# A change to a kernel

A Trainium2 kernel in raw Bass. Each change is traced through the code before it is run; then its result is given, and at the end why.

## The inputs

From the reference program:

~~~python
kernel_name = 'mk_macaron_d1_jaxref_r8_19df3a'
~~~

The reference program's inputs, by name, type and shape:

~~~text
L0_attn_x: float32 [2, 1024, 256]
L0_attn_Wq: float32 [256, 256]
L0_attn_Wk: float32 [256, 256]
L0_attn_Wv: float32 [256, 256]
L0_attn_Wo: float32 [256, 256]
L0_attn_Wg1: float32 [256, 16]
L0_attn_Wg2: float32 [16, 256]
L0_attn_norm_weight: float32 [256]
L0_ffn_gate_weight: float32 [32, 256]
L0_ffn_w1: float32 [32, 128, 256]
L0_ffn_w2: float32 [32, 256, 128]
L0_ffn_w3: float32 [32, 128, 256]
L0_ffn_sw1: float32 [256, 256]
L0_ffn_sw2: float32 [256, 256]
L0_ffn_sw3: float32 [256, 256]
~~~

## The kernel

This version passes the check below. Parts that the changes do not touch are left out, as marked.

~~~python
import numpy as np
import concourse.bass as bass
from concourse import mybir
from contextlib import ExitStack
F32 = mybir.dt.float32
F16 = mybir.dt.float16
I32 = mybir.dt.int32
ALU = mybir.AluOpType
ACT = mybir.ActivationFunctionType
AX = mybir.AxisListType
P = 128
B, N, H = 2, 1024, 256
T = B * N
NT = T // P
KC = H // P
E, I = 32, 128
# ... lines 17 to 21 left out
CH = N // P
# ... lines 23 to 32 left out
def constant_layout():
    parts = [("ident", P), ("before", P), ("iota", P), ("token", NT), ("rank0", NT), ("block", P),
             ("head", HC), ("decay_k", HEADS), ("decay_c", KC), ("decay_q", KC * P), ("cos", CH * HD), ("sin", CH * HD), ("decay", HEADS * P)]
# ... lines 36 to 46 left out
def hold(eng, sem, value, held):
    wait(eng, sem, value)
    eng.sem_inc(held, 1)
class Chain:
# ... lines 51 to 56 left out
    def loop(self, turns, steps, body, start=0):
        before = self.n
        with self.eng.Fori(start, start + turns) as it:
            self.n, self.k = it * steps + (before - start * steps), 0
            body(it)
            assert self.k == steps, (self.k, steps)
        self.n = before + turns * steps
def program(nc, x_in, w13_in, w2_in, gate_in, sw13_in, sw2_in, wqkv_in, wg2_in, wo_in, nw_in,
            const_in, out, table, y_table):
    ctx = ExitStack()
    with ctx:
# ... lines 68 to 97 left out
        s_held = sem("s_held")
# ... lines 99 to 121 left out
        def statistics(dve, ch, i, st, mv, s_var):
            ch(nc.vector.bn_stats(st[:, :], x[:, bass.ds(i * H, H)]))
            dve.sem_inc(s_held, 1)
            nc.vector.bn_aggr(mv, st[:, :]).then_inc(s_var, 1)
        def inverse_root(chp, out, value, width, eps, ready):
            chp(nc.gpsimd.tensor_tensor(out, value, eps, ALU.add))
# ... lines 128 to 143 left out
        def route(f, sem, slots, combine, group):
            with ExitStack() as mem:
# ... lines 146 to 183 left out
                with nc.Block() as block:
# ... lines 185 to 205 left out
                    def _(pool):
# ... lines 207 to 216 left out
                        for it in range(T // TB):
# ... lines 218 to 220 left out
                            for u in range(4):
                                i = it * 4 + u
                                wait(pool, s_yc, i + 1)
                                nc.gpsimd.tensor_tensor(x[:, i * H:(i + 1) * H], x[:, i * H:(i + 1) * H],
                                                        ys[u % 2][:, :], ALU.add).then_inc(s_xa, 1)
# ... lines 226 to 270 left out
                    def _(dve):
# ... lines 272 to 291 left out
                        nc.vector.tensor_copy(before16[:, :], c("before"))
# ... lines 293 to 302 left out
                        ch(nc.vector.tensor_reduce(red[:, :], v3(sc[:, :], E), AX.X, ALU.add))
                        ch(nc.vector.reciprocal(red[:, :], red[:, :]))
                        ch(nc.vector.tensor_tensor(v3(sc[:, :], E), v3(sc[:, :], E), wide(red[:, :], E), ALU.mult))
                        def scales():
                            wait(dve, s_sum, 1)
                            ch(nc.vector.tensor_reduce(total[:, :], bPos[:, 0:NG], AX.X, ALU.add))
                            ch(nc.vector.tensor_scalar(exponent[:, :], total[:, :].bitcast(I32), 24, None,
                                                       ALU.arith_shift_right))
                            nc.vector.tensor_scalar(w_scale[:, :], exponent[:, :], -2.0 ** 23, 204 * 2.0 ** 23,
                                                    ALU.mult, ALU.add).then_inc(s_scale, 1)
                            ch(nc.vector.tensor_scalar(h_scale[:, :], exponent[:, :], 2.0 ** 23, 39 * 2.0 ** 23,
                                                       ALU.mult, ALU.add))
# ... lines 315 to 320 left out
                        def choose(mask, val, n, k):
                            v, m, a, b = v3(val, n), v3(mask, n), t1[:, 0:NT * n], t2[:, 0:NT * n]
# ... lines 323 to 328 left out
                            ch(nc.vector.tensor_reduce(red[:, :], m, AX.X, ALU.add))
                            ch(nc.vector.tensor_tensor_scan(b, ones[:, 0:NT * n], a, 0.0, ALU.mult, ALU.add))
                            ch(nc.vector.tensor_reduce(red2[:, :], v3(a, n), AX.X, ALU.add))
                            ch(nc.vector.tensor_tensor(red2[:, :], v3(b, n)[:, :, n - 1], red2[:, :], ALU.subtract))
                            ch(nc.vector.tensor_tensor(red2[:, :], red2[:, :], red[:, :], ALU.subtract))
                            ch(nc.vector.tensor_scalar(red2[:, :], red2[:, :], float(k), None, ALU.add))
                            ch(nc.vector.tensor_tensor(v3(b, n), v3(b, n), wide(red2[:, :], n), ALU.is_le))
                            ch(nc.vector.tensor_tensor(a, a, b, ALU.mult))
                            ch(nc.vector.tensor_tensor(mask, mask, a, ALU.add))
# ... lines 338 to 341 left out
                        ch(nc.vector.tensor_scalar(start[:, :], bPos[:, G16:G16 + NG], float(P - 1), None, ALU.add))
# ... lines 343 to 345 left out
                        ch(nc.vector.tensor_tensor_scan(end[:, :], ones[:, 0:NG], start[:, :], 0.0, ALU.mult, ALU.add))
                        ch(nc.vector.tensor_tensor(start[:, :], end[:, :], start[:, :], ALU.subtract))
                        ch(nc.vector.tensor_scalar(start[:, :], start[:, :], float(P), None, ALU.mult))
                        ch(nc.vector.tensor_tensor(v3(slot[:, :], NG), v3(bPos[:, 0:G16], NG),
                                                   start[:, :].unsqueeze(1).broadcast_to([P, NT, NG]), ALU.add))
                        ch(nc.vector.tensor_tensor_scan(t1[:, 0:G16], ones[:, 0:G16], gm[:, :], 0.0, ALU.mult, ALU.add))
                        ch(nc.vector.tensor_tensor(v3(t1[:, 0:G16], NG), v3(t1[:, 0:G16], NG),
                                                   wide(c("rank0"), NG), ALU.subtract))
                        for k in range(TOPG):
# ... lines 355 to 357 left out
                            ch(nc.vector.tensor_reduce(v3(slot3[:, :], TOPG)[:, :, k], v3(t2[:, 0:G16], NG),
                                                       AX.X, ALU.add))
# ... lines 360 to 394 left out
                        ch(nc.vector.tensor_reduce(t1[:, 0:ST], cm, AX.X, ALU.add))
# ... lines 396 to 400 left out
                        ch(nc.vector.tensor_reduce(red[:, :], v3(wts[:, :], E), AX.X, ALU.add))
                        ch(nc.vector.tensor_scalar(red[:, :], red[:, :], 1e-20, None, ALU.add))
# ... lines 403 to 499 left out
        def experts(f, sem, slots, group):
            with ExitStack() as mem:
# ... lines 502 to 518 left out
                with nc.Block() as block:
                    @block.gpsimd
                    def _(pool):
                        with pool.Fori(0, ST // (2 * R)) as it:
                            for w in range(2):
# ... lines 524 to 526 left out
                                for u in range(R):
                                    hold(pool, s_free, it * 2 * R + w * R + u + 1, s_held)
# ... lines 529 to 533 left out
                    def _(pe):
# ... lines 535 to 572 left out
                        def step(t, u, q, mid=True, out=True, ahead=True):
                            if ahead:
                                transpose_in(t + 1, (u + 1) % R, q + (u == R - 1))
                            up(t, u)
                            if mid:
                                transpose_mid(t - 1, u - 1)
                            if out:
                                down(t - 2, u - 2)
                        transpose_in(0, 0, 0)
                        wait(pe, s_big, SHIFT * 16)
                        for t in range(R):
                            step(t, t, 0, t > 0, t > 1)
                        with pe.Fori(1, ST // R - 1) as it:
                            for u in range(R):
                                step(it * R + u, u, it)
                        for u in range(R):
                            step(ST - R + u, u, ST // R - 1, ahead=(u < R - 1))
# ... lines 590 to 593 left out
                    def _(act):
# ... lines 595 to 599 left out
                        def step(t, u, yq, out=True, tile=True, ahead=True):
                            if tile and ahead:
                                copy_in(t + 1, u + 1)
                            if tile:
                                wait(act, s_h, t + 1)
                                wait(act, s_g, t + 1)
                                nc.scalar.activation(s1[u % 2][:, :], bH1[u % 2][:, :], ACT.Silu,
                                                     scale=h_scale[:, :].bitcast(F32)).then_inc(s_s, 1)
                            if out:
                                wait(act, s_yp, t - 1)
                                wait(act, s_yst[(u - 2) % R], yq * 16 + 16)
                                nc.scalar.copy(y[(u - 2) % R][:, :], bY[:, 0:H]).then_inc(s_y, 1)
                        copy_in(0, 0)
                        for t in range(R):
                            step(t, t, 0, t > 1)
                        with act.Fori(1, ST // R - 1) as it:
                            for u in range(R):
                                step(it * R + u, u, it - (u < 2))
                        for u in range(R):
                            step(ST - R + u, u, ST // R - 1 - (u < 2), ahead=u < R - 1)
                        step(ST, 0, ST // R - 1, tile=False)
                        step(ST + 1, 1, ST // R - 1, tile=False)
                    @block.vector
                    def _(dve):
# ... lines 624 to 648 left out
                        def step(t, u, ahead=True, mid=True):
                            if ahead:
                                low_in(t + 1, u + 1)
                            product(t, u)
                            if mid:
                                copy_mid(t - 1, u - 1)
                        low_in(0, 0)
                        for t in range(R):
                            step(t, t, mid=t > 0)
                        with dve.Fori(1, ST // R - 1) as it:
                            for u in range(R):
                                step(it * R + u, u)
                        for u in range(R):
                            step(ST - R + u, u, ahead=u < R - 1)
# ... lines 663 to 665 left out
                        for u in range(R):
                            sp.sem_inc(s_yst[u], 16)
                        with sp.Fori(0, ST // R) as it:
                            for u in range(R):
                                wait(sp, s_y, it * R + u + 2)
                                sp.dma_start(y_table[bass.ds((it * R + u) * P, P), :], y[u][:, :]
                                             ).then_inc(s_yst[u], 16)
                        for u in range(R):
                            wait(sp, s_yst[u], ST // R * 16 + 16)
        def gather_back(combine):
            f = 1
            def sem(name):
                return ctx.enter_context(nc.semaphore(name))
            with ExitStack() as mem:
                rows = [mem.enter_context(nc.sbuf_tensor(f"back{u}_{f}", [P, H], F32)) for u in range(2 * TOPG)]
                window = [mem.enter_context(nc.sbuf_tensor(f"bwin{u}_{f}", [P, TOPG], I32)) for u in range(2)]
                s_win, s_add, s_out = sem("b_win"), sem("b_add"), sem("s_out")
                s_rows = [sem(f"b_rows{u}") for u in range(2)]
                with nc.Block() as block:
                    @block.gpsimd
                    def _(pool):
                        with pool.Fori(0, NT // 2) as it:
                            for u in range(2):
                                wait(pool, s_add, it * 2 + u + 1)
                                nc.gpsimd.tensor_copy(window[u][:, :], combine[:, bass.ds((it * 2 + u) * TOPG, TOPG)]
                                                      ).then_inc(s_win, 1)
                                hold(pool, s_win, it * 2 + u + 1, s_held)
                                for k in range(TOPG):
                                    pool.indirect_dma_start(
                                        out=rows[u * TOPG + k][:, :], out_offset=None, in_=y_table,
                                        in_offset=bass.IndirectOffsetOnAxis(ap=window[u][:, k:k + 1], axis=0)
                                    ).then_inc(s_rows[u], 16)
                    @block.vector
                    def _(dve):
                        dve.sem_inc(s_add, 2)
                        def body(it):
                            for u in range(2):
                                xs = x[:, bass.ds((it * 2 + u) * H, H)]
                                wait(dve, s_rows[u], (it + 1) * TOPG * 16)
                                for k in range(TOPG):
                                    ch(nc.vector.tensor_tensor(xs, xs, rows[u * TOPG + k][:, :], ALU.add))
                                dve.sem_inc(s_add, 1)
                        ch.loop(NT // 2, 2 * TOPG, body)
                    @block.sync
                    def _(sp):
                        with sp.Fori(0, NT) as i:
                            wait(sp, s_add, i + 3)
                            sp.dma_start(out[bass.ds(i * P, P), :], x[:, bass.ds(i * H, H)]).then_inc(s_out, 16)
                        wait(sp, s_out, NT * 16)
        def attention(combine):
            with ExitStack() as mem:
                def sb(name, shape, dt=F32):
                    return mem.enter_context(nc.sbuf_tensor(f"{name}_a", shape, dt))
                def pair(name, width, rows=P):
                    return [sb(f"{name}{b}", [rows, width]) for b in range(B)]
                def sem(name):
                    return ctx.enter_context(nc.semaphore(f"a_{name}"))
                st2, mv2, rstd2 = pair("st2_", 6), pair("mv2_", 2), pair("rstd2_", 1)
                st, mv, rstd, window = pair("st", 6), pair("mv", 2), pair("rstd", 1), [
                    mem.enter_context(nc.sbuf_tensor(f"awin{b}", [P, TOPG], I32)) for b in range(B)]
                back = [pair(f"back{k}_", H) for k in range(TOPG)]
                xn, xt, sig, v, g1 = pair("xn", H), pair("xt", H), sb("sig", [P, 2 * H]), pair("v", H), sb("g1", [HEADS, P])
                xg, qk, swap, rot, kd = pair("xg", H), pair("qk", 2 * H), pair("swap", 2 * H), pair("rot", 2 * H), pair("kd", H)
                qT, kT, qd, qx = pair("qT", H), pair("kT", H), pair("qd", H), sb("qx", [P, HEADS * P])
                score, state, outer = pair("score", HEADS * P), pair("state", H), sb("outer", [P, H])
                ms, rs, oT = pair("ms", HEADS), pair("rs", HEADS), pair("oT", H)
                s_var, s_rstd, s_var2, s_rstd2 = (sem(n) for n in ("var", "rstd", "var2", "rstd2"))
                s_win, s_add = sem("win"), sem("add")
                s_back = [sem(f"back{b}") for b in range(B)]
                (xn_ok, tx_ok, xt_ok, proj_ok, pv_ok, sig_ok, v_ok, qx_ok, gate_ok, sg_ok, qk_ok, cos_ok, swap_ok, rot_ok, kd_ok, tt_ok,
                 qt_ok, qd_ok, sp_ok, sm_ok, o_ok, u_ok, ms_ok, rs_ok, xg_ok, ot_ok, oa_ok, wo_ok, xa_ok) = (
                    sem(n) for n in ("xn tx xt proj pv sig v qx gate sg qk cos swap rot kd tt qt qd sp sm o u ms rs xg ot "
                                     "oa wo xa").split())
                bXT, bQK, bV, bGate, bTT, bS, bO = bank[0], bank[1], bank[2], bank[3], bank[4], bank[5:7], bank[7]
                def heads(ap):
                    return ap.rearrange("p (h d) -> p h d", d=HD)
                HEADS_AT = (0, 2, 1, 3)
                def run(stages, loop):
                    def step(n, b):
                        for stage, ahead in stages:
# ... lines 746 to 755 stand in the diff
                    def _(pe):
                        def loop(first, end, body):
                            with pe.Fori(first, end) as n:
                                body(n)
                        for s, k in ((tx_ok, 2), (proj_ok, 2), (pv_ok, 2), (gate_ok, 2), (tt_ok, 2), (o_ok, 2), (ot_ok, 2), (wo_ok, 2)):
                            pe.sem_inc(s, k)
                        def transpose_x(n, b, j):
                            wait(pe, xn_ok, j + 1)
                            wait(pe, xt_ok, j + 1)
                            wait(pe, oa_ok, j + 1)
                            for k in range(KC):
                                last = nc.tensor.transpose(bXT[:, k * P:(k + 1) * P], xn[b][:, k * P:(k + 1) * P], ident)
                            last.then_inc(tx_ok, 1)
                        def project_qk(n, b, j):
                            wait(pe, xt_ok, j + 2)
                            wait(pe, qk_ok, j + 2)
                            for k in range(KC):
                                last = nc.tensor.matmul(bQK[:, :], xt[b][:, k * P:(k + 1) * P],
                                                        wqkv[:, k * QKV:k * QKV + 2 * H],
                                                        start=(k == 0), stop=(k == KC - 1))
                            last.then_inc(proj_ok, 1)
                        def project_v(n, b, j):
                            wait(pe, v_ok, j + 1)
                            for k in range(KC):
                                nc.tensor.matmul(bV[:, 0:H], xt[b][:, k * P:(k + 1) * P],
                                                 wqkv[:, k * QKV + 2 * H:k * QKV + 3 * H],
                                                 start=(k == 0), stop=(k == KC - 1))
                            for k in range(KC):
                                last = nc.tensor.matmul(bV[0:HEADS, H:H + P], wqkv[:, k * QKV + 3 * H:(k + 1) * QKV],
                                                        xt[b][:, k * P:(k + 1) * P], start=(k == 0), stop=(k == KC - 1))
                            last.then_inc(pv_ok, 1)
                        def gate_out(n, b, j):
                            wait(pe, v_ok, j + 2)
                            wait(pe, sg_ok, j + 1)
                            wait(pe, xa_ok, j + 1)
                            nc.tensor.matmul(bGate[:, 0:H], g1[:, :], wg2[:, :], start=True, stop=True
                                             ).then_inc(gate_ok, 1)
                        def transpose_qk(n, b, j):
                            wait(pe, rot_ok, j + 3)
                            wait(pe, qt_ok, j + 1)
                            for k in range(2 * KC):
                                last = nc.tensor.transpose(bTT[:, k * P:(k + 1) * P], rot[b][:, k * P:(k + 1) * P], ident)
                            last.then_inc(tt_ok, 1)
                        def scores(p):
                            def stage(n, b, j):
                                wait(pe, qx_ok, j * 2 + p // 2 + 1)
                                wait(pe, sm_ok, j * 4 + p + 1)
                                r = HEADS_AT[p]
                                k = r * 4 // HC
                                nc.tensor.matmul(bS[p % 2][:, :], kT[b][:, k * P:(k + 1) * P],
                                                 qx[:, r * 4 * P:(r + 1) * 4 * P], start=True, stop=True
                                                 ).then_inc(sp_ok, 1)
                            return stage
                        def before(n, b, j):
                            wait(pe, qd_ok, j + 3)
                            wait(pe, u_ok, j + 2)
                            for k in range(KC):
                                nc.tensor.matmul(bO[:, H + k * P:H + (k + 1) * P], qd[b][:, k * P:(k + 1) * P],
                                                 state[b][:, k * P:(k + 1) * P], start=(k == 0), stop=False,
                                                 skip_group_check=True)
                        def within(p):
                            def stage(n, b, j):
                                wait(pe, sm_ok, j * 4 + 3 + p)
                                for h in range(HEADS_AT[p] * 4, HEADS_AT[p] * 4 + 4):
                                    nc.tensor.matmul(bO[:, H + h * HD:H + (h + 1) * HD],
                                                     score[b][:, h * P:(h + 1) * P],
                                                     v[b][:, h * HD:(h + 1) * HD], start=False,
                                                     stop=(h == HEADS - 1), skip_group_check=True)
                            return stage
                        def update(n, b, j):
                            wait(pe, kd_ok, j + 3)
                            for k in range(KC):
                                last = nc.tensor.matmul(bO[:, k * P:(k + 1) * P], kd[b][:, k * P:(k + 1) * P],
                                                        v[b][:, k * P:(k + 1) * P], start=True, stop=True)
                            last.then_inc(o_ok, 1)
                        def transpose_o(n, b, j):
                            wait(pe, xg_ok, j + 1)
                            wait(pe, oa_ok, j + 3)
                            wait(pe, xt_ok, last_of(j + 4, NT + 1))
                            for k in range(KC):
                                last = nc.tensor.transpose(bXT[:, k * P:(k + 1) * P], xg[b][:, k * P:(k + 1) * P], ident)
                            last.then_inc(ot_ok, 1)
                        def project_o(n, b, j):
                            wait(pe, oa_ok, j + 4)
                            wait(pe, sg_ok, last_of(j + 4, NT + 1))
                            for k in range(KC):
                                last = nc.tensor.matmul(bGate[:, 0:H], oT[b][:, k * P:(k + 1) * P], wo[:, k * H:(k + 1) * H],
                                                        start=(k == 0), stop=(k == KC - 1))
                            last.then_inc(wo_ok, 1)
                        run([(project_qk, 0), (scores(0), -1), (scores(1), -1), (project_v, 0), (scores(2), -1),
                             (gate_out, 0), (transpose_o, -2), (before, -1), (within(0), -1), (scores(3), -1),
                             (within(1), -1), (transpose_x, 1), (project_o, -2), (within(2), -1), (transpose_qk, 0),
                             (within(3), -1), (update, -1)], loop)
                    @block.scalar
                    def _(act):
                        def loop(first, end, body):
                            with act.Fori(first, end) as n:
                                body(n)
                        for s, k in ((xt_ok, 1), (sig_ok, 1), (v_ok, 1), (sg_ok, 1), (qt_ok, 1), (oa_ok, 3)):
                            act.sem_inc(s, k)
                        def copy_xt(n, b, j):
                            wait(act, tx_ok, j + 3)
                            wait(act, pv_ok, j + 1)
                            nc.scalar.copy(xt[b][:, :], bXT[:, 0:H]).then_inc(xt_ok, 1)
                        def sigmoid_qk(n, b, j):
                            wait(act, proj_ok, j + 3)
                            wait(act, qk_ok, j + 2)
                            nc.scalar.activation(sig[:, :], bQK[:, :], ACT.Sigmoid).then_inc(sig_ok, 1)
                        def copy_v(n, b, j):
                            wait(act, pv_ok, j + 3)
                            wait(act, o_ok, j + 1)
                            wait(act, gate_ok, j + 2)
                            nc.scalar.copy(g1[:, :], bV[0:HEADS, H:H + P])
                            nc.scalar.copy(v[b][:, :], bV[:, 0:H]).then_inc(v_ok, 1)
                        def sigmoid_gate(n, b, j):
                            wait(act, gate_ok, j + 3)
                            wait(act, ot_ok, j + 1)
                            nc.scalar.activation(xg[b][:, :], bGate[:, 0:H], ACT.Sigmoid).then_inc(sg_ok, 1)
                        def copy_qk(n, b, j):
                            wait(act, tt_ok, j + 3)
                            wait(act, o_ok, j + 1)
                            wait(act, qd_ok, j + 1)
                            nc.scalar.copy(kT[b][:, :], bTT[:, H:2 * H])
                            wait(act, sp_ok, j * 4)
                            for h in range(HC):
                                last = nc.scalar.activation(
                                    qx[:, :].rearrange("p (k h t) -> p k h t", k=KC, h=HC)[:, :, h, :],
                                    bTT[:, 0:H].rearrange("p (k t) -> p k t", k=KC), ACT.Copy, scale=c("head", h, h + 1))
                                if h % 4 == 3:
                                    last.then_inc(qx_ok, 1)
                            nc.scalar.copy(qT[b][:, :], bTT[:, 0:H]).then_inc(qt_ok, 1)
                        def copy_ot(n, b, j):
                            wait(act, ot_ok, j + 3)
                            wait(act, wo_ok, j + 1)
                            for k in range(KC):
                                last = nc.scalar.activation(oT[b][:, k * P:(k + 1) * P], bXT[:, k * P:(k + 1) * P],
                                                            ACT.Copy, scale=nw[:, k:k + 1])
                            last.then_inc(oa_ok, 1)
# ... lines 894 to 900 stand in the diff
                            nc.gpsimd.tensor_copy(window[b][:, :], combine[:, bass.ds((n + b * CH) * TOPG, TOPG)]
                                                  ).then_inc(s_win, 1)
                            hold(pool, s_win, j + 1, s_held)
                            for k in range(TOPG):
                                pool.indirect_dma_start(
                                    out=back[k][b][:, :], out_offset=None, in_=y_table,
                                    in_offset=bass.IndirectOffsetOnAxis(ap=window[b][:, k:k + 1], axis=0)
                                ).then_inc(s_back[b], 16)
                        def rstd_x(n, b, j):
                            wait(pool, s_var, j + 1)
                            inverse_root(chp, rstd[b][:, :], mv[b][:, 1:2], 1, eps_ln[:, :], s_rstd)
                        def swapped(n, b, j):
                            wait(pool, qk_ok, j + 3)
                            hold(pool, rot_ok, j + 1, s_held)
                            for a in range(2):
                                o, i = a * HD // 2, (1 - a) * HD // 2
                                s = const[:, bass.ds(n * HD + (CONST["sin"][0] + o), HD // 2)]
                                last = nc.gpsimd.tensor_tensor(
                                    heads(swap[b][:, :])[:, :, o:o + HD // 2], heads(qk[b][:, :])[:, :, i:i + HD // 2],
                                    s.unsqueeze(1).broadcast_to([P, 2 * HEADS, HD // 2]), ALU.mult)
                            last.then_inc(swap_ok, 1)
                        def decayed_k(n, b, j):
                            wait(pool, rot_ok, j + 3)
                            wait(pool, o_ok, j + 1)
                            nc.gpsimd.tensor_tensor(heads(kd[b][:, :]), heads(rot[b][:, H:2 * H]),
                                                    c("decay_k").unsqueeze(2).broadcast_to([P, HEADS, HD]), ALU.mult
                                                    ).then_inc(kd_ok, 1)
                        def decayed_q(n, b, j):
                            wait(pool, qt_ok, j + 2)
                            wait(pool, o_ok, j + 1)
                            nc.gpsimd.tensor_tensor(qd[b][:, :], qT[b][:, :], c("decay_q"), ALU.mult).then_inc(qd_ok, 1)
                        def rstd_next(n, b, j):
                            wait(pool, s_var2, j + 1)
                            chp(nc.gpsimd.tensor_tensor(rstd2[b][:, :], mv2[b][:, 1:2], eps_ln[:, :], ALU.add))
                            pool.sem_inc(s_held, 1)
                            nc.gpsimd.tensor_tensor(rstds[:, bass.ds(n + b * CH, 1)], rstd2[b][:, :], half[:, 0:1],
                                                    ALU.pow).then_inc(s_rstd2, 1)
                        def rms(n, b, j):
# ... lines 939 to 945 stand in the diff
                        for s, k in ((qk_ok, 2), (rot_ok, 2), (sm_ok, 2), (u_ok, 2), (xa_ok, 3)):
                            dve.sem_inc(s, k)
                        for b in range(B):
                            ch(nc.vector.memset(state[b][:, :], 0.0))
                        dve.sem_inc(s_add, 2)
                        def add_rows(n, b, j):
                            i = n + b * CH
                            xs = x[:, bass.ds(i * H, H)]
                            wait(dve, s_back[b], (n + 1) * TOPG * 16)
                            for k in range(TOPG):
                                ch(nc.vector.tensor_tensor(xs, xs, back[k][b][:, :], ALU.add))
                            dve.sem_inc(s_add, 1)
                            statistics(dve, ch, i, st[b], mv[b][:, :], s_var)
                        def norm(n, b, j):
                            wait(dve, tx_ok, j + 1)
                            wait(dve, s_rstd, j + 1)
                            normalise(xn[b][:, :], n + b * CH, mv[b][:, 0:1], rstd[b][:, :]).then_inc(xn_ok, 1)
                        def silu(n, b, j):
                            wait(dve, sig_ok, j + 2)
                            wait(dve, swap_ok, j + 1)
                            nc.vector.tensor_tensor(qk[b][:, :], sig[:, :], bQK[:, :], ALU.mult).then_inc(qk_ok, 1)
                        def cosine(n, b, j):
                            wait(dve, tt_ok, j + 1)
                            wait(dve, kd_ok, j + 1)
                            wait(dve, qk_ok, j + 3)
                            cos = const[:, bass.ds(n * HD + CONST["cos"][0], HD)]
                            nc.vector.tensor_tensor(heads(rot[b][:, :]), heads(qk[b][:, :]),
                                                    cos.unsqueeze(1).broadcast_to([P, 2 * HEADS, HD]), ALU.mult
                                                    ).then_inc(cos_ok, 1)
                        def rotate(n, b, j):
                            wait(dve, cos_ok, j + 1)
                            wait(dve, swap_ok, j + 3)
                            nc.vector.tensor_tensor(rot[b][:, :], rot[b][:, :], swap[b][:, :], ALU.add).then_inc(rot_ok, 1)
                        def decay_scores(p):
                            def stage(n, b, j):
                                r = HEADS_AT[p]
                                if p == 0:
                                    wait(dve, o_ok, j + 1)
                                wait(dve, sp_ok, j * 4 + p + 1)
                                nc.vector.tensor_tensor(score[b][:, r * 4 * P:(r + 1) * 4 * P], bS[p % 2][:, :],
                                                        c("decay", r * 4 * P, (r + 1) * 4 * P), ALU.mult
                                                        ).then_inc(sm_ok, 1)
                            return stage
                        def gated(n, b, j):
                            wait(dve, o_ok, j + 3)
                            wait(dve, sg_ok, j + 2)
                            nc.vector.tensor_tensor(outer[:, :].rearrange("p (k c) -> p k c", k=KC),
                                                    bO[:, 0:H].rearrange("p (k c) -> p k c", k=KC),
                                                    c("block").unsqueeze(1).broadcast_to([P, KC, P]), ALU.mult)
                            ch(nc.vector.tensor_tensor(xg[b][:, :], xg[b][:, :], bO[:, H:2 * H], ALU.mult))
                            for k in range(KC):
                                s = state[b][:, k * P:(k + 1) * P]
                                nc.vector.scalar_tensor_tensor(s, s, c("decay_c", k, k + 1), outer[:, k * P:(k + 1) * P],
                                                               ALU.mult, ALU.add).then_inc(ch.sem, 1)
                            ch.n, ch.k = ch.n + KC, ch.k + KC
                            wait(dve, ch.sem, ch.n)
                            ch(nc.vector.scalar_tensor_tensor(outer[:, :], xg[b][:, :], 1.0 / HD, xg[b][:, :],
                                                              ALU.mult, ALU.mult))
                            dve.sem_inc(u_ok, 1)
                            nc.vector.tensor_reduce(ms[b][:, :], heads(outer[:, :]), AX.X, ALU.add).then_inc(ms_ok, 1)
                        def scale_heads(n, b, j):
                            wait(dve, rs_ok, j + 1)
                            nc.vector.tensor_tensor(heads(xg[b][:, :]), heads(xg[b][:, :]),
                                                    rs[b][:, :].unsqueeze(2).broadcast_to([P, HEADS, HD]), ALU.mult
                                                    ).then_inc(xg_ok, 1)
                        def add(n, b, j):
# ... lines 1012 to 1025 stand in the diff
def constants():
    p = np.arange(P)
    head = np.arange(KC)[:, None] * (P // HD) + p[None, :] // HD
    slope = (2.0 ** (-8.0 * (np.arange(HEADS) + 1.0) / HEADS))
    half = HD // 2
    theta = (10000.0 ** (-2.0 * np.arange(half) / HD)).astype(np.float32)
    angle = (np.arange(N, dtype=np.float32)[:, None] * theta[None, :]).astype(np.float64)
    cos, sin = (f(angle).reshape(CH, P, half).transpose(1, 0, 2) for f in (np.cos, np.sin))
    gap = p[None, :] - p[:, None]
    decay = np.stack([np.where(gap >= 0, np.exp(-slope[h] * np.maximum(gap, 0)), 0.0)
                      for h in range(HEADS)], 1)
    values = {
        "ident": np.eye(P), "before": (p[:, None] < p[None, :]), "iota": np.tile(p, (P, 1)),
        "token": p[:, None] + P * np.arange(NT)[None, :],
        "rank0": np.tile(TOPG * np.arange(NT) + 1, (P, 1)),
        "block": p[:, None] // HD == p[None, :] // HD,
        "head": p[:, None] // HD == np.arange(HC)[None, :],
        "decay_k": np.exp(-slope[None, :] * (P - 1.0 - p[:, None])),
        "decay_c": np.exp(-slope[head] * P).T,
        "decay_q": np.exp(-slope[head][:, :, None] * (p + 1.0)).transpose(1, 0, 2).reshape(P, -1),
        "cos": np.concatenate([cos, cos], 2).reshape(P, -1),
        "sin": np.concatenate([-sin, sin], 2).reshape(P, -1),
        "decay": decay.reshape(P, -1),
    }
    out = np.concatenate([np.asarray(values[name], np.float32) for name in CONST], 1)
    assert out.shape == (P, CONST_W)
    return np.ascontiguousarray(out)
def kernel(**inputs):
    import concourse.bacc as bacc
    from concourse.bass_utils import run_bass_kernel_spmd
    a = {k.split("_", 2)[2]: np.asarray(v) for k, v in inputs.items()}
    def rows(m, chunks):
        return m.reshape(chunks, P, -1).transpose(1, 0, 2).reshape(P, -1)
    w13 = np.stack([a["w1"], a["w3"]]).reshape(2, NG, EG, I, KC, P).transpose(5, 1, 4, 0, 2, 3)
    arrays = {
        "x": a["x"].reshape(T, H),
        "w13": w13.reshape(P, -1),
        "w2": a["w2"].transpose(2, 0, 1).reshape(I, -1),
        "gate": rows(a["gate_weight"].T, KC),
        "sw13": rows(np.concatenate([a["sw1"].T, a["sw3"].T], 1), KC),
        "sw2": rows(a["sw2"].T, KS),
        "wqkv": rows(np.concatenate([a["Wq"], a["Wk"], a["Wv"], a["Wg1"]], 1), KC),
        "wg2": a["Wg2"],
        "wo": rows(a["Wo"], KC),
        "nw": rows(a["norm_weight"][:, None], KC),
        "const": constants(),
    }
    arrays = {k: np.ascontiguousarray(v) for k, v in arrays.items()}
    nc = bacc.Bacc("TRN2", target_bir_lowering=False, num_devices=1)
    args = [nc.dram_tensor("in_" + k, v.shape, F32, kind="ExternalInput").ap() for k, v in arrays.items()]
    args.append(nc.dram_tensor("out_x", (T, H), F32, kind="ExternalOutput").ap())
    args.append(nc.dram_tensor("token_table", (T, ROW), F32, kind="Internal").ap())
    args.append(nc.dram_tensor("slot_table", (ST * P, H), F32, kind="Internal").ap())
    program(nc, *args)
    result = run_bass_kernel_spmd(nc, [{"in_" + k: v for k, v in arrays.items()}], core_ids=[0])
    return result.results[0]["out_x"].reshape(B, N, H)
~~~

## The check

Each version is built for the chip and then run in the instruction-level simulator with its race detector on. The run must end, and the outputs must be finite and agree with the reference within bounds. A version can fail by a data race, a semaphore race, a deadlock, NaN or inf, wrong values, a read of memory that it has not written, or a refusal by the build. The simulator fills memory that was never written with NaN and refuses most reads of bytes that still belong to an earlier tile.

## Change 1, to the kernel above

~~~diff
--- before.py
+++ after.py
@@ -746,10 +746,10 @@
                             m, c = n + (b + ahead) // B, (b + ahead) % B
                             if not isinstance(m, int) or 0 <= m < CH:
                                 stage(m, c, m * B + c)
-                    for j in range(-3, B):
+                    for j in range(-3, 2 * B):
                         step(j // B, j % B)
-                    loop(1, CH - 2, lambda n: [step(n, b) for b in range(B)])
-                    for j in range((CH - 2) * B, NT + 2):
+                    loop(2, CH - 2, lambda n: [step(n, b) for b in range(B)])
+                    for j in range((CH - 2) * B, NT + 3):
                         step(j // B, j % B)
                 with nc.Block() as block:
                     @block.tensor
@@ -894,7 +894,7 @@
                         run([(copy_qk, -1), (sigmoid_qk, 0), (copy_v, 0), (sigmoid_gate, 0), (copy_ot, -2), (copy_xt, 1)], loop)
                     @block.gpsimd
                     def _(pool):
-                        for s in (swap_ok, kd_ok, qd_ok):
+                        for s in (swap_ok, kd_ok, qd_ok, s_rstd2):
                             pool.sem_inc(s, 2)
                         def gather_rows(n, b, j):
                             hold(pool, s_add, j + 1, s_held)
@@ -939,7 +939,7 @@
                             wait(pool, ms_ok, j + 1)
                             inverse_root(chp, rs[b][:, :], ms[b][:, :], HEADS, eps_rms[:, :], rs_ok)
                         run([(decayed_q, -1), (swapped, 0), (gather_rows, 3), (decayed_k, 0), (rstd_x, 2), (rms, -1),
-                             (rstd_next, -2)],
+                             (rstd_next, -3)],
                             lambda first, end, body: chp.loop(end - first, 3 * B, body, first))
                     @block.vector
                     def _(dve):
@@ -1012,14 +1012,16 @@
                             wait(dve, wo_ok, j + 3)
                             xs = x[:, bass.ds((n + b * CH) * H, H)]
                             nc.vector.tensor_tensor(xs, xs, bGate[:, 0:H], ALU.add).then_inc(xa_ok, 1)
+                        def stats_next(n, b, j):
+                            i = n + b * CH
                             hold(dve, xa_ok, j + 4, s_held)
-                            i = n + b * CH
+                            hold(dve, s_rstd2, j + 1, s_held)
                             statistics(dve, ch, i, st2[b], mv2[b][:, :], s_var2)
                             wait(dve, s_var2, j + 1)
                             ch(nc.vector.tensor_copy(mean_var[:, bass.ds(2 * i, 2)], mv2[b][:, :]))
                         mask = [decay_scores(p) for p in range(4)]
                         run([(norm, 1), (mask[0], -1), (mask[1], -1), (silu, 0), (scale_heads, -2), (cosine, 0),
-                             (mask[2], -1), (rotate, 0), (mask[3], -1), (add_rows, 2), (add, -2), (gated, -1)],
+                             (mask[2], -1), (rotate, 0), (mask[3], -1), (stats_next, -3), (add_rows, 2), (gated, -1), (add, -2)],
                             lambda first, end, body: ch.loop(end - first, B * (KC + 2 + TOPG + 3), body, first))
         ffn(0, attention)
         ffn(1, gather_back)
~~~

### Trace

1. The hunks in order:
- `run`: prologue `range(-3, B)` becomes `range(-3, 2 * B)`, the loop starts at 2, and the tail ends at `NT + 3`. All engines are touched.
- Pool preamble: `s_rstd2` gains an initial 2.
- Pool stage list: `rstd_next` moves from -2 to -3.
- DVE: `add` is split. `stats_next` takes the `xa_ok` hold, a new hold on `s_rstd2`, `st2`, `mv2`, `s_var2` and `mean_var`.
- DVE order: `stats_next` at -3 stands before `add_rows`, and `gated` now precedes `add`.

2. Loop coverage, with B=2, CH=8, NT=16. The prologue covers j=-3..3, the loop n=2..5 covers j=4..11, and the tail covers j=12..18, so there is no gap or repeat. For `ahead`=-3: at j=3, b=1, m = 1+(1-3)//2 = 0 and c=0, which is unit 0. At n=2, b=0, m = n-2 = 0 and c=1, unit 1. At j=18, m = 9+(0-3)//2 = 7 and c=1, unit 15. For `gather_rows` at +3, j=11 gives unit 14 and j=12 gives unit 15. In the loop m is not an int and so is unguarded, but its units run from 1 to 14. For the -2 stages, j=18 gives m=8, which the guard drops. Coverage is exact.

3. Chain counts. DVE per step: `gated` has 2 chained calls plus KC, `add_rows` has TOPG plus one in `statistics`, and `stats_next` has one in `statistics` plus the copy. The sum is KC+2+TOPG+3, the same as the unchanged argument `B * (KC + 2 + TOPG + 3)`. On Pool, `rstd_next` still gives one `chp`, so 3*B is not altered by the move. `Chain.loop` forms `it * steps + (before - start * steps)`, so at it=start=2 it yields `before`. The loop's new start is absorbed.

4. Does `stats_next` see x after the residual add? `xa_ok` starts at 3, and `add(j)` brings it to j+4. `hold(dve, xa_ok, j + 4, s_held)` in step j+3 precedes `add(j+1)`, which stands later in that step. For j=0, 4 is reached by `add(0)` at step 2. For j=15, 19 is reached at step 17 and used at step 18. The value identifies one increment, and the read of x follows its write.

5. Can `mv2[b]` be overwritten while Pool reads it? `s_rstd2` is 2 at the start, then 3+j after `rstd_next(j)`. `hold(dve, s_rstd2, j + 1, s_held)`: j=0 and j=1 need 1 and 2, met by the preamble. j=2 needs 3, that is `rstd_next(0)` finished, and its chained first add read `mv2[0]`. j=15 needs 16, that is `rstd_next(13)`. All increments come from Pool in order, and within attention only DVE waits on the semaphore. The bytes are protected and no other increment can satisfy the wait early.

6. `rstd2[b]` and `st2[b]`. Pool writes `rstd2[b]` for u only after `wait(pool, s_var2, j + 1)`, and that aggregate came after DVE saw `rstd_next(u-2)` complete. `st2[b]` is rewritten after DVE has waited for `s_var2` of u-2. The copy to `mean_var` follows its own `wait(dve, s_var2, j + 1)`. Producer and reuse are both ordered.

7. Does the moved `gated` create a hazard on `outer` or `ms`? Its first instruction writes `outer` while the previous `tensor_reduce` may still be reading it. That reduce raises `ms_ok`, Pool's `rms` turns it into `rs_ok`, and `scale_heads` at -2, in the next step before `gated`, waits `rs_ok`. That covers `outer`, and `ms[b]` too. `add` touches only x and `bGate`, so swapping the two shares no bytes.

8. `bGate` (bank 3) with `add` later. At step n, `gate_out(n)` writes it, `sigmoid_gate(n)` reads it, and `project_o(n-2)` writes after `sg_ok` n+2. `add(n-2)` then reads it. `gate_out(n+1)` waits `xa_ok` n+2, which is 3+(n-1), exactly `add(n-2)`. The Trainium skill's PSUM page warns that two engines in one bank and quadrant collide; these waits keep PE, ACT and DVE apart. For bO, `before` waits `u_ok`, raised after the chained reads in `gated`. No collision opens.

9. Does `gated` before `add` close a cycle? `gated(n-1)` needs `update(n-1)`, the last PE stage of step n. Ahead of it on PE:
- `project_o(n-2)` needs `oa_ok` from `copy_ot`, hence `transpose_o`, hence `scale_heads`, early in DVE's step.
- `within(3)` needs mask 3, before `gated`.
- `transpose_x` needs `norm`, first in the step.
- `transpose_qk` needs `rotate`, also before.
- `gate_out(n)` needs `add(n-3)`, from step n-1.
Nothing on PE before `update` needs `add(n-2)`, so no cycle arises.

10. Does the new hold close a cycle with Pool? At DVE step n, `stats_next(n-3)` needs `rstd_next(n-5)`, which Pool runs at step n-2. That needs `stats_next(n-5)`, DVE step n-2, and `rms(n-3)`, which needs `gated(n-3)`, also step n-2. Conversely Pool at the end of step n waits for DVE's `stats_next(n-3)` in step n. DVE stages before that need `swapped(n)`, earlier in Pool's step n, plus `rms(n-2)` and `rstd_x(n+1)` from Pool step n-1. PE's `before(n-1)`, on which mask 3 depends through `scores(3)`, needs `decayed_q(n-1)`, first in Pool's step n. `add_rows(n+2)` now follows `stats_next`; its gather was issued in Pool step n-1, which needed `add_rows(n)` from DVE step n-2. Every edge points backward.

11. End of the block: `stats_next(15)` and `rstd_next(15)` both run at j=18, so all 16 columns of `mean_var` and `rstds` are written. `s_held` gets 16 more increments from `stats_next`, and no printed line waits on it. No new tensor or operand form appears.

12. Weighing: no fault was met. The riskiest access is the `bn_aggr` write to `mv2[b]` against Pool's read two units earlier, closed by `hold(dve, s_rstd2, j + 1, s_held)` with its initial 2. The forecast is that the version passes.

Verdict before the run: it passes the check (chance of passing: 88 in 100).

### Result

The version passed the check.

## Why change 1 passed

A near version failed with a data race:

~~~text
RaceCondition: Single-core race (core 0)
WRITE(mv2_1_a) without proper synchronization with prior op READ(mv2_1_a) which is Pool instruction #349, but this WRITE is only synchronized with Pool instructions through #348.
Prior Instruction I-5313 :  PL TensorTensor wait:S[a_var2]>=14 out=[dt.float32@rstd2_1_a_set:[[1, 128], [1, 1]]] in=[dt.float32@mv2_1_a_set+1:[[2, 128], [1, 1]], dt.float32@eps_ln_set:[[1, 128], [1, 1]]] op=AluOpType.add  update:S[s_chp]++1
Current Instruction I-6094 : DVE BNStatsAggregate out=[dt.float32@mv2_1_a_set:[[2, 128], [1, 2]]] in=[dt.float32@st2_1_a_set:[[6, 128], [1, 6]]]  update:S[a_var2]++1
~~~

From that version to this one:

~~~diff
--- before.py
+++ after.py
@@ -895,5 +895,5 @@
                     @block.gpsimd
                     def _(pool):
-                        for s in (swap_ok, kd_ok, qd_ok):
+                        for s in (swap_ok, kd_ok, qd_ok, s_rstd2):
                             pool.sem_inc(s, 2)
                         def gather_rows(n, b, j):
@@ -1016,4 +1016,5 @@
                             i = n + b * CH
                             hold(dve, xa_ok, j + 4, s_held)
+                            hold(dve, s_rstd2, j + 1, s_held)
                             statistics(dve, ch, i, st2[b], mv2[b][:, :], s_var2)
                             wait(dve, s_var2, j + 1)
~~~

The split moves the statistics of the finished rows into `stats_next` at -3, and `rstd_next` to -3 behind it. The place most easily broken is the reuse of `mv2[b]`: `bn_aggr` on the Vector engine writes it for unit j, while Pool's first add in `rstd_next` for unit j-2, the same b, may still be reading it. Nothing else in `stats_next` waits for that Pool read: `xa_ok` is raised by the Vector engine itself.

`hold(dve, s_rstd2, j + 1, s_held)` closes it. With the initial 2 from `for s in (swap_ok, kd_ok, qd_ok, s_rstd2)`, the count after `rstd_next(j)` is j+3, so unit j needs j+1, which is `rstd_next(j-2)` complete. Its final `pow` follows its chained add, the reader of `mv2`.

The near version lacks just these two lines. Its message names the pair: Pool's add reading `mv2_1_a`, I-5313, which waits `a_var2` >= 14 (j=13), and the later `BNStatsAggregate` I-6094 writing `mv2_1_a`, which was synchronized with Pool only through #348, one instruction short of the read, #349. By the buffer and order the writer is likely unit 15, whose hold here asks for 16, the value that `rstd_next(13)` gives.

The trace in hindsight. The forecast was right. Step 5 decided it: 16 for j=15 is `rstd_next(13)`, the very reader in the near version's message.

One step has false words. Step 11 says "all 16 columns of `mean_var` and `rstds` are written". `rstds` gets one column per unit, but `mean_var[:, bass.ds(2 * i, 2)]` takes two, so 32 columns of `mean_var` are written. The coverage of all 16 units, which the step argues for, holds.

The pass settles the doubts over a cycle in steps 9 and 10 and over `bGate` in step 8 for the checker; the chip was not run.

To carry over. When a stage that refills a small per-batch buffer is moved away from its old neighbours, find a wait on the other engine's last read of that buffer, and check that its initial count makes unit j wait for the unit that last used the same copy.
